# First version of a single-core, manually synchronised kernel for two pre-norm GNN blocks: index and window setup, LayerNorm, four gather and one-hot scatter passes, and the MLPs with BatchNorm

A Trainium2 kernel in raw Bass, reviewed for correctness before it was run.

## The reference

~~~python
import numpy as np
import jax
import jax.numpy as jnp
def _softmax(x, axis=-1):
    return jax.nn.softmax(x, axis=axis)
def _gelu(x):
    return jax.nn.gelu(x, approximate=True)
def _silu(x):
    return jax.nn.silu(x)
def _sigmoid(x):
    return jax.nn.sigmoid(x)
def _layernorm(x, axis=-1, eps=1e-05):
    m = jnp.mean(x, axis=axis, keepdims=True)
    v = jnp.var(x, axis=axis, keepdims=True)
    return (x - m) / jnp.sqrt(v + eps)
def _scatter_add(tgt, idx, src, axis=0):
    return tgt.at[idx].add(src)
def _segment_sum(src, seg, n):
    return jax.ops.segment_sum(src, seg, n)
kernel_name = 'mk_gnn_preln_d2_gnn_r8_997d68'
def setup_inputs(seed: int=0):
    np.random.seed(seed)
    _w = jnp.asarray
    def _rec_inputs():
        import jax
        import jax.numpy as jnp
        _gk = jax.random.key(seed)
        x = -0.000202 + 1 * jax.random.normal(jax.random.fold_in(_gk, 1), (6250, 128), jnp.float32)
        src = jax.random.randint(jax.random.fold_in(_gk, 2), (100000,), 0, 6250, jnp.int32)
        dst = jnp.minimum((6250 * jax.random.uniform(jax.random.fold_in(_gk, 3), (100000,)) ** 2.0).astype(jnp.int32), 49999)
        _o = jnp.argsort(dst, stable=True)
        src = src[_o]
        dst = dst[_o]
        edge_attr_128 = 7.68618e-05 + 1.00005 * jax.random.normal(jax.random.fold_in(_gk, 11), (100000, 128), jnp.float32)
        return (x, src, dst, edge_attr_128)
    x, src, dst, edge_attr_128 = _rec_inputs()
    def _L0_gnn_setup():
        import jax, jax.numpy as jnp
        import numpy as np
        N_NODES = 6250
        BN_EPS = 1e-05
        def _gine_layer(x, src, dst, edge_attr, W1l, b1l, gl, bl, W2l, b2l):
            msg = jax.nn.relu(x[src] + edge_attr)
            agg = jax.ops.segment_sum(msg, dst, num_segments=N_NODES)
            h = (x + agg) @ W1l + b1l
            mu = jnp.mean(h, axis=0)
            var = jnp.mean(jnp.square(h - mu), axis=0)
            h = (h - mu) * jax.lax.rsqrt(var + BN_EPS) * gl + bl
            h = jax.nn.relu(h)
            h = jax.nn.relu(h @ W2l + b2l)
            return jax.nn.relu(h)
        key = jax.random.key(seed)
        ks = jax.random.split(key, 10)
        n, e, d, L = (N_NODES, 62500, 128, 2)
        x = jax.random.normal(ks[0], (n, d), dtype=jnp.float32)
        edge_index = jax.random.randint(ks[1], (2, e), 0, n, dtype=jnp.int64)
        edge_attr = jax.random.normal(ks[2], (e, d), dtype=jnp.float32)
        W1 = jax.random.normal(ks[3], (L, d, d), dtype=jnp.float32) * 0.05
        b1 = jax.random.normal(ks[4], (L, d), dtype=jnp.float32) * 0.02
        gamma = 1.0 + 0.1 * jax.random.normal(ks[5], (L, d), dtype=jnp.float32)
        beta = 0.1 * jax.random.normal(ks[6], (L, d), dtype=jnp.float32)
        W2 = jax.random.normal(ks[7], (L, d, d), dtype=jnp.float32) * 0.05
        b2 = jax.random.normal(ks[8], (L, d), dtype=jnp.float32) * 0.02
        return {'x': x, 'edge_index': edge_index, 'edge_attr': edge_attr, 'W1': W1, 'b1': b1, 'gamma': gamma, 'beta': beta, 'W2': W2, 'b2': b2}
    _L0_gnn_all = _L0_gnn_setup()
    _L0_gnn_in = {k: v for k, v in _L0_gnn_all.items() if k in ('W1', 'b1', 'gamma', 'beta', 'W2', 'b2')}
    del _L0_gnn_all
    def _L1_gnn_setup():
        import jax, jax.numpy as jnp
        import numpy as np
        N_NODES = 6250
        N_EDGES = 100000
        D = 128
        def _gin_conv(x, edge_index, wA, bA, wB, bB, eps):
            src, dst = (edge_index[0], edge_index[1])
            agg = jax.ops.segment_sum(x[src], dst, num_segments=x.shape[0])
            h = (1.0 + eps) * x + agg
            h = jax.nn.relu(h @ wA.T + bA) @ wB.T + bB
            return h
        key = jax.random.key(seed)
        ks = jax.random.split(key, 8)
        std = 1.0 / np.sqrt(D)
        inp = {'features': jax.random.normal(ks[0], (N_NODES, D), dtype=jnp.float32), 'edge_index': jax.random.randint(ks[1], (2, N_EDGES), 0, N_NODES, dtype=jnp.int64), 'w1a': jax.random.normal(ks[2], (D, D), dtype=jnp.float32) * std, 'b1a': jnp.zeros((D,), dtype=jnp.float32), 'w1b': jax.random.normal(ks[3], (D, D), dtype=jnp.float32) * std, 'b1b': jnp.zeros((D,), dtype=jnp.float32), 'eps1': jnp.float32(0.0), 'w2a': jax.random.normal(ks[4], (D, D), dtype=jnp.float32) * std, 'b2a': jnp.zeros((D,), dtype=jnp.float32), 'w2b': jax.random.normal(ks[5], (D, D), dtype=jnp.float32) * std, 'b2b': jnp.zeros((D,), dtype=jnp.float32), 'eps2': jnp.float32(0.0)}
        return inp
    _L1_gnn_all = _L1_gnn_setup()
    _L1_gnn_in = {k: v for k, v in _L1_gnn_all.items() if k in ('w1a', 'b1a', 'w1b', 'b1b', 'eps1', 'w2a', 'b2a', 'w2b', 'b2b', 'eps2')}
    del _L1_gnn_all
    return {'x': x, 'src': src, 'dst': dst, 'edge_attr_128': edge_attr_128, 'L0_gnn_W1': _L0_gnn_in['W1'], 'L0_gnn_b1': _L0_gnn_in['b1'], 'L0_gnn_gamma': _L0_gnn_in['gamma'], 'L0_gnn_beta': _L0_gnn_in['beta'], 'L0_gnn_W2': _L0_gnn_in['W2'], 'L0_gnn_b2': _L0_gnn_in['b2'], 'L1_gnn_w1a': _L1_gnn_in['w1a'], 'L1_gnn_b1a': _L1_gnn_in['b1a'], 'L1_gnn_w1b': _L1_gnn_in['w1b'], 'L1_gnn_b1b': _L1_gnn_in['b1b'], 'L1_gnn_eps1': _L1_gnn_in['eps1'], 'L1_gnn_w2a': _L1_gnn_in['w2a'], 'L1_gnn_b2a': _L1_gnn_in['b2a'], 'L1_gnn_w2b': _L1_gnn_in['w2b'], 'L1_gnn_b2b': _L1_gnn_in['b2b'], 'L1_gnn_eps2': _L1_gnn_in['eps2']}
def reference(x, src, dst, edge_attr_128, L0_gnn_W1, L0_gnn_b1, L0_gnn_gamma, L0_gnn_beta, L0_gnn_W2, L0_gnn_b2, L1_gnn_w1a, L1_gnn_b1a, L1_gnn_w1b, L1_gnn_b1b, L1_gnn_eps1, L1_gnn_w2a, L1_gnn_b2a, L1_gnn_w2b, L1_gnn_b2b, L1_gnn_eps2):
    import jax
    import jax.numpy as jnp
    def _L0_gnn_ref(x, edge_index, edge_attr, W1, b1, gamma, beta, W2, b2):
        import jax, jax.numpy as jnp
        import numpy as np
        N_NODES = 6250
        BN_EPS = 1e-05
        def _gine_layer(x, src, dst, edge_attr, W1l, b1l, gl, bl, W2l, b2l):
            msg = jax.nn.relu(x[src] + edge_attr)
            agg = jax.ops.segment_sum(msg, dst, num_segments=N_NODES)
            h = (x + agg) @ W1l + b1l
            mu = jnp.mean(h, axis=0)
            var = jnp.mean(jnp.square(h - mu), axis=0)
            h = (h - mu) * jax.lax.rsqrt(var + BN_EPS) * gl + bl
            h = jax.nn.relu(h)
            h = jax.nn.relu(h @ W2l + b2l)
            return jax.nn.relu(h)
        src, dst = (edge_index[0], edge_index[1])
        L = W1.shape[0]
        for l in range(L):
            x = _gine_layer(x, src, dst, edge_attr, W1[l], b1[l], gamma[l], beta[l], W2[l], b2[l])
        return x
    def _L1_gnn_ref(features, edge_index, w1a, b1a, w1b, b1b, eps1, w2a, b2a, w2b, b2b, eps2):
        import jax, jax.numpy as jnp
        import numpy as np
        N_NODES = 6250
        N_EDGES = 100000
        D = 128
        def _gin_conv(x, edge_index, wA, bA, wB, bB, eps):
            src, dst = (edge_index[0], edge_index[1])
            agg = jax.ops.segment_sum(x[src], dst, num_segments=x.shape[0])
            h = (1.0 + eps) * x + agg
            h = jax.nn.relu(h @ wA.T + bA) @ wB.T + bB
            return h
        x = jax.nn.relu(_gin_conv(features, edge_index, w1a, b1a, w1b, b1b, eps1))
        x = _gin_conv(x, edge_index, w2a, b2a, w2b, b2b, eps2)
        return x
    edge_index = jnp.stack([src, dst])
    h = jnp.maximum(_layernorm(x, axis=-1), 0.0)
    x = x + _L0_gnn_ref(h, edge_index, edge_attr_128, L0_gnn_W1, L0_gnn_b1, L0_gnn_gamma, L0_gnn_beta, L0_gnn_W2, L0_gnn_b2)
    h = jnp.maximum(_layernorm(x, axis=-1), 0.0)
    x = x + _L1_gnn_ref(h, edge_index, L1_gnn_w1a, L1_gnn_b1a, L1_gnn_w1b, L1_gnn_b1b, L1_gnn_eps1, L1_gnn_w2a, L1_gnn_b2a, L1_gnn_w2b, L1_gnn_b2b, L1_gnn_eps2)
    return x
_drawn_inputs = setup_inputs
def setup_inputs(seed=0):
    import zlib
    import numpy as np
    out = dict(_drawn_inputs(seed))
    spreads = {'L1_gnn_b1a': (0.0, 0.8),
     'L1_gnn_b1b': (0.0, 0.447),
     'L1_gnn_b2a': (0.0, 0.8),
     'L1_gnn_b2b': (0.0, 0.8)}
    factors = {'edge_attr_128': 8.0,
     'L0_gnn_b1': 8.0,
     'L0_gnn_gamma': 6.108,
     'L0_gnn_beta': 2.954,
     'L0_gnn_b2': 3.635}
    for name, (base, spread) in spreads.items():
        noise = np.random.default_rng([zlib.crc32(name.encode()), seed]).standard_normal(out[name].shape)
        drawn = base * np.exp(spread * noise) if base else spread * noise
        out[name] = jnp.asarray(drawn.astype(out[name].dtype))
    for name, factor in factors.items():
        out[name] = (out[name] * factor).astype(out[name].dtype)
    return out
~~~

## The kernel

A first version; none has passed the check yet.

The kernel runs all four message-passing layers in one program, with explicit semaphores between the five engines. Edges are taken in 196 supertiles of 512. Rows are gathered by indirect DMA, and each sorted supertile is reduced by a one-hot matmul into a 128-column window that VectorE adds into a feature-major accumulator. Four slots let loading, gathering, summing, ReLU, matmul and window addition overlap. Between edge passes the MLPs run feature-major in groups of 512 columns, BatchNorm comes from `bn_stats`/`bn_aggr`, and transposes return rows to the DRAM node table.

~~~python
from contextlib import ExitStack
import concourse.bass as bass
from concourse import mybir
ALU = mybir.AluOpType
ACT = mybir.ActivationFunctionType
AX_X = mybir.AxisListType.X
F32 = mybir.dt.float32
I32 = mybir.dt.int32
P = 128
NODES = 6250
EDGES = 100000
D = 128
EPP = 4
SUP = P * EPP
SUPERS = -(-EDGES // SUP)
TAIL_START = EDGES - SUP
OVERLAP = SUPERS * SUP - EDGES
SLOTS = 4
TURNS = SUPERS // SLOTS
WIN = 128
BLOCKS = -(-NODES // P)
PADDED = BLOCKS * P
ACC = PADDED + WIN
GB = 4
GROUPS = -(-BLOCKS // GB)
FIRST = P
SECOND = SUPERS - FIRST
LAST_BLOCK = NODES - (BLOCKS - 1) * P
LN_EPS = 1e-5
BN_EPS = 1e-5
LAYERS = 4
assert SUPERS % SLOTS == 0 and OVERLAP % EPP == 0 and SECOND <= P
def group_blocks(g):
    return range(g * GB, min((g + 1) * GB, BLOCKS))
def group_cols(g):
    return g * GB * P, len(group_blocks(g)) * P
def real_cols(g):
    c0, n = group_cols(g)
    return min(n, NODES - c0)
def gnn_kernel(nc, x, src, dst, edge_attr, W1, b1, gamma, beta, W2, b2,
               w1a, b1a, w1b, b1b, eps1, w2a, b2a, w2b, b2b, eps2, out):
    with ExitStack() as ctx:
        ctx.enter_context(nc.allow_non_contiguous_dma(reason="columns of biases"))
        def sb(name, shape, dt=F32):
            return ctx.enter_context(nc.sbuf_tensor(name, shape, dt))
        def sem(name):
            return ctx.enter_context(nc.semaphore(name))
        table = nc.dram_tensor("node_table", [PADDED, D], F32, kind="Internal").ap()
        ident = sb("ident", [P, P])
        iota0 = sb("iota0", [P, WIN])
        w_first = sb("w_first", [P, LAYERS, D])
        w_second = sb("w_second", [P, LAYERS, D])
        w_rows = sb("w_rows", [P, 4, D])
        bias_first = sb("bias_first", [P, LAYERS])
        bias_second = sb("bias_second", [P, LAYERS])
        bn_gamma = sb("bn_gamma", [P, 2])
        bn_beta = sb("bn_beta", [P, 2])
        eps_col = sb("eps_col", [P, 2])
        one_eps = sb("one_eps", [P, 2])
        small_eps = sb("small_eps", [P, 1])
        raw = sb("raw", [P, 4, SUP], I32)
        flt = sb("flt", [P, 4, SUP])
        win_stat = sb("win_stat", [P, 2, 3])
        src_all = sb("src_all", [P, SUPERS + SLOTS, EPP], I32)
        loc_all = sb("loc_all", [P, SUPERS, EPP])
        base_f = sb("base_f", [1, SUPERS])
        spread_f = sb("spread_f", [1, 2])
        cur_base_f = sb("cur_base_f", [1, SUPERS])
        cur_base = sb("cur_base", [1, SUPERS], I32)
        cur_iota = sb("cur_iota", [P, WIN])
        rounds_i = sb("rounds_i", [1, 2], I32)
        rows_x = sb("rows_x", [P, BLOCKS, D])
        rows_h = sb("rows_h", [P, BLOCKS, D])
        acc = sb("acc", [P, ACC])
        hid = sb("hid", [P, PADDED])
        ln_stats = sb("ln_stats", [P, BLOCKS, 6])
        ln_mv = sb("ln_mv", [P, BLOCKS, 2])
        ln_rstd = sb("ln_rstd", [P, BLOCKS])
        bn_stats = sb("bn_stats", [P, GROUPS, 6])
        bn_mv = sb("bn_mv", [P, 2])
        bn_std = sb("bn_std", [P, 1])
        bn_scale = sb("bn_scale", [P, 1])
        bn_shift = sb("bn_shift", [P, 1])
        bn_tmp = sb("bn_tmp", [P, 1])
        idx = sb("idx", [P, SLOTS, EPP], I32)
        xg = sb("xg", [P, SLOTS, EPP, D])
        ea = sb("ea", [P, SLOTS, EPP, D])
        hot = sb("hot", [P, SLOTS, EPP, WIN])
        psW = ctx.enter_context(nc.psum_tensor("psW", [P, SLOTS, 512], F32))
        psG = ctx.enter_context(nc.psum_tensor("psG", [P, 4, 512], F32))
        params_loaded = sem("params_loaded")
        x_loaded = [sem(f"x_loaded{g}") for g in range(GROUPS)]
        src_loaded = sem("src_loaded")
        dst_loaded = sem("dst_loaded")
        consts_made = sem("consts_made")
        pad_cleared = sem("pad_cleared")
        weights_turned = sem("weights_turned")
        weights_ready = sem("weights_ready")
        src_float = sem("src_float")
        src_turned = sem("src_turned")
        src_ready = sem("src_ready")
        loc_float = sem("loc_float")
        loc_turned = sem("loc_turned")
        loc_ready = sem("loc_ready")
        stat_ready = sem("stat_ready")
        base_turned = sem("base_turned")
        rounds_ready = sem("rounds_ready")
        vec = sem("vec")
        ln_var_ready = sem("ln_var_ready")
        ln_std_ready = sem("ln_std_ready")
        normed = sem("normed")
        rows_ready = sem("rows_ready")
        table_written = sem("table_written")
        cols_turned = sem("cols_turned")
        cols_ready = sem("cols_ready")
        first_done = sem("first_done")
        hid_ready = sem("hid_ready")
        bn_var_ready = sem("bn_var_ready")
        bn_std_ready = sem("bn_std_ready")
        bn_ready = sem("bn_ready")
        act_ready = sem("act_ready")
        second_done = sem("second_done")
        next_ready = sem("next_ready")
        rows_turned = sem("rows_turned")
        acc_scaled = sem("acc_scaled")
        resid_ready = sem("resid_ready")
        round_step = sem("round_step")
        bn_step = sem("bn_step")
        out_written = sem("out_written")
        idx_ready = [sem(f"idx_ready{u}") for u in range(SLOTS)]
        gathered = [[sem(f"gathered{u}_{j}") for j in range(EPP)] for u in range(SLOTS)]
        ea_loaded = [sem(f"ea_loaded{u}") for u in range(SLOTS)]
        summed = [sem(f"summed{u}") for u in range(SLOTS)]
        reduced = [sem(f"reduced{u}") for u in range(SLOTS)]
        added = [sem(f"added{u}") for u in range(SLOTS)]
        msg_ready = [sem(f"msg_ready{u}") for u in range(SLOTS)]
        hot_ready = [sem(f"hot_ready{u}") for u in range(SLOTS)]
        table_b = table.rearrange("(b p) d -> p b d", p=P)
        LG = GROUPS
        PARAMS = 16 * (2 * 6 + 4 + 4 + 2)
        def turn_number(eng, rounds, layer, r, i):
            return eng.snap((rounds * layer + r) * TURNS + i + 1)
        block = ctx.enter_context(nc.Block())
        @block.sync
        def _(sp):
            half = FIRST * SUP
            for k, (arr, s) in enumerate(((src, src_loaded), (dst, dst_loaded))):
                sp.dma_start(raw[:, 2 * k, :], arr[0:half].rearrange("(s e) -> s e", e=SUP)).then_inc(s, 16)
                sp.dma_start(raw[0:SECOND - 1, 2 * k + 1, :],
                             arr[half:half + (SECOND - 1) * SUP].rearrange("(s e) -> s e", e=SUP)).then_inc(s, 16)
                sp.dma_start(raw[SECOND - 1:SECOND, 2 * k + 1, :],
                             arr[TAIL_START:EDGES].rearrange("(s e) -> s e", s=1)).then_inc(s, 16)
            sp.wait_ge(pad_cleared, 1)
            for g in range(GROUPS):
                b0, nb = g * GB, len(group_blocks(g))
                if g < GROUPS - 1:
                    sp.dma_start(rows_x[:, b0:b0 + nb, :],
                                 x[b0 * P:(b0 + nb) * P, :].rearrange("(b p) d -> p b d", p=P)).then_inc(x_loaded[g], 16)
                else:
                    sp.dma_start(rows_x[0:LAST_BLOCK, b0, :], x[b0 * P:NODES, :]).then_inc(x_loaded[g], 16)
            for l in range(2):
                sp.dma_start(w_first[:, l, :], W1[l]).then_inc(params_loaded, 16)
                sp.dma_start(w_second[:, l, :], W2[l]).then_inc(params_loaded, 16)
                for dst_col, a in ((bias_first[:, l:l + 1], b1), (bias_second[:, l:l + 1], b2),
                                   (bn_gamma[:, l:l + 1], gamma), (bn_beta[:, l:l + 1], beta)):
                    sp.dma_start(dst_col, a[l:l + 1, :].rearrange("o d -> d o")).then_inc(params_loaded, 16)
            for k, a in enumerate((w1a, w1b, w2a, w2b)):
                sp.dma_start(w_rows[:, k, :], a).then_inc(params_loaded, 16)
            for dst_col, a in ((bias_first[:, 2:3], b1a), (bias_second[:, 2:3], b1b),
                               (bias_first[:, 3:4], b2a), (bias_second[:, 3:4], b2b)):
                sp.dma_start(dst_col, a.rearrange("(d o) -> d o", o=1)).then_inc(params_loaded, 16)
            for k, a in enumerate((eps1, eps2)):
                sp.dma_start(eps_col[:, k:k + 1],
                             a.rearrange("(o e) -> o e", o=1).broadcast_to((P, 1))).then_inc(params_loaded, 16)
            def store_table(version):
                for g in range(GROUPS):
                    b0, nb = g * GB, len(group_blocks(g))
                    sp.wait_ge(rows_ready, version * LG + g + 1)
                    sp.dma_start(table_b[:, b0:b0 + nb, :], rows_h[:, b0:b0 + nb, :]).then_inc(table_written, 16)
            def load_supertile(u, n, first):
                sp.wait_ge(reduced[u], n)
                sp.dma_start(ea[:, u, :, :].rearrange("p j d -> p (j d)"),
                             edge_attr[bass.DynSlice(first, SUP), :].rearrange("(p j) d -> p (j d)", j=EPP)
                             ).then_inc(ea_loaded[u], 16)
            def load_edges(layer, rounds):
                with sp.Fori(0, rounds) as r:
                    with sp.Fori(0, TURNS - 1) as i:
                        n = turn_number(sp, rounds, layer, r, i)
                        for u in range(SLOTS):
                            load_supertile(u, n, (i * SLOTS + u) * SUP)
                    n = turn_number(sp, rounds, layer, r, TURNS - 1)
                    for u in range(SLOTS):
                        load_supertile(u, n, min(((TURNS - 1) * SLOTS + u) * SUP, TAIL_START))
            sp.wait_ge(rounds_ready, 1)
            rounds = sp.value_load(rounds_i[0:1, 0:1], min_val=1, max_val=BLOCKS)
            store_table(0)
            load_edges(0, rounds)
            store_table(1)
            load_edges(1, rounds)
            store_table(2)
            store_table(3)
            for g in range(GROUPS):
                b0, nb = g * GB, len(group_blocks(g))
                sp.wait_ge(rows_ready, LAYERS * LG + g + 1)
                if g < GROUPS - 1:
                    sp.dma_start(out[b0 * P:(b0 + nb) * P, :].rearrange("(b p) d -> p b d", p=P),
                                 rows_h[:, b0:b0 + nb, :]).then_inc(out_written, 16)
                else:
                    sp.dma_start(out[b0 * P:NODES, :], rows_h[0:LAST_BLOCK, b0, :]).then_inc(out_written, 16)
            sp.wait_ge(out_written, 16 * GROUPS)
        @block.gpsimd
        def _(pool):
            nc.gpsimd.memset(rows_x[:, BLOCKS - 1, :], 0.0).then_inc(pad_cleared, 1)
            nc.gpsimd.memset(acc[:, PADDED:ACC], 0.0).then_inc(consts_made, 1)
            nc.gpsimd.iota(iota0[:, :], pattern=[[1, WIN]], base=0, channel_multiplier=0,
                           allow_small_or_imprecise_dtypes=True).then_inc(consts_made, 1)
            nc.gpsimd.memset(small_eps[:, :], LN_EPS).then_inc(consts_made, 1)
            nc.gpsimd.memset(ident[:, :], 0.0).then_inc(consts_made, 1)
            pool.wait_ge(consts_made, 4)
            nc.gpsimd.affine_select(out=ident[:, :], in_=ident[:, :], compare_op=ALU.not_equal, fill=1.0,
                                    base=0, pattern=[[-1, P]], channel_multiplier=1).then_inc(consts_made, 1)
            pool.wait_ge(rounds_ready, 1)
            rounds = pool.value_load(rounds_i[0:1, 0:1], min_val=1, max_val=BLOCKS)
            for layer in range(LAYERS):
                pool.wait_ge(table_written, 16 * GROUPS * (layer + 1))
                with pool.Fori(0, rounds) as r:
                    with pool.Fori(0, TURNS) as i:
                        n = turn_number(pool, rounds, layer, r, i)
                        for u in range(SLOTS):
                            pool.wait_ge(idx_ready[u], n)
                            pool.wait_ge(summed[u] if layer < 2 else reduced[u], n)
                            for j in range(EPP):
                                nc.gpsimd.indirect_dma_start(
                                    xg[:, u, j, :], None, table,
                                    bass.IndirectOffsetOnAxis(ap=idx[:, u, j:j + 1], axis=0),
                                ).then_inc(gathered[u][j], 16)
        @block.scalar
        def _(act):
            for half in range(2):
                rows = (FIRST, SECOND)[half]
                act.wait_ge(src_turned, half + 1)
                act.copy(src_all[:, half * FIRST:half * FIRST + rows, :].rearrange("p s j -> p j s"),
                         psG[:, half, :].rearrange("p (j s) -> p j s", j=EPP)[:, :, 0:rows]).then_inc(src_ready, 1)
            act.wait_ge(src_ready, 2)
            act.copy(src_all[:, SUPERS:SUPERS + SLOTS, :], src_all[:, 0:SLOTS, :]).then_inc(src_ready, 1)
            for u in range(SLOTS):
                act.copy(idx[:, u, :], src_all[:, u, :]).then_inc(idx_ready[u], 1)
            def norm_rows(q, version):
                act.wait_ge(ln_var_ready, q + 1)
                act.activation(ln_rstd[:, :], ln_mv[:, :, 1], ACT.Sqrt, bias=small_eps[:, 0:1]).then_inc(ln_std_ready, 1)
                if version > 0:
                    act.wait_ge(table_written, 16 * LG * version)
                for g in range(GROUPS):
                    b = slice(g * GB, g * GB + len(group_blocks(g)))
                    act.wait_ge(normed, q * LG + g + 1)
                    act.activation(rows_h[:, b, :], rows_h[:, b, :], ACT.Relu).then_inc(rows_ready, 1)
                    if g >= 2:
                        turn_out(q, g - 2)
                for g in range(GROUPS - 2, GROUPS):
                    turn_out(q, g)
            def turn_out(q, g):
                c0, w = group_cols(g)
                act.wait_ge(cols_turned, q * LG + g + 1)
                if q == 0:
                    act.copy(acc[:, c0:c0 + w], psG[:, g % 4, 0:w]).then_inc(cols_ready, 1)
                else:
                    act.activation(acc[:, c0:c0 + w], psG[:, g % 4, 0:w], ACT.Copy,
                                   scale=one_eps[:, 0:1]).then_inc(cols_ready, 1)
            def edges(layer, rounds):
                with act.Fori(0, rounds) as r:
                    with act.Fori(0, TURNS) as i:
                        n = turn_number(act, rounds, layer, r, i)
                        nxt = act.snap(n + 1)
                        n16 = act.snap(n * 16)
                        for u in range(SLOTS):
                            if layer < 2:
                                act.wait_ge(summed[u], nxt)
                                act.activation(ea[:, u, :, :], ea[:, u, :, :], ACT.Relu).then_inc(msg_ready[u], 1)
                            else:
                                for j in range(EPP):
                                    act.wait_ge(gathered[u][j], n16)
                            s = act.snap(i * SLOTS + (u + SLOTS))
                            act.copy(idx[:, u, :], src_all[:, bass.DynSlice(s, 1), :].rearrange("p o j -> p (o j)")
                                     ).then_inc(idx_ready[u], 1)
            def mlp(layer):
                for g in range(GROUPS):
                    c0, w = group_cols(g)
                    act.wait_ge(first_done, layer * LG + g + 1)
                    act.activation(hid[:, c0:c0 + w], psG[:, g % 4, 0:w], ACT.Identity if layer < 2 else ACT.Relu,
                                   bias=bias_first[:, layer:layer + 1]).then_inc(hid_ready, 1)
                if layer < 2:
                    act.wait_ge(bn_var_ready, layer + 1)
                    act.activation(bn_std[:, :], bn_mv[:, 1:2], ACT.Sqrt, bias=small_eps[:, 0:1]).then_inc(bn_std_ready, 1)
                    act.wait_ge(bn_ready, layer + 1)
                    act.wait_ge(hid_ready, (layer + 1) * LG)
                    for g in range(GROUPS):
                        c0, w = group_cols(g)
                        act.activation(hid[:, c0:c0 + w], hid[:, c0:c0 + w], ACT.Relu, bias=bn_shift[:, 0:1],
                                       scale=bn_scale[:, 0:1]).then_inc(act_ready, 1)
                if layer in (0, 2):
                    version = (1, None, 3)[layer]
                    act.wait_ge(table_written, 16 * LG * version)
                    for g in range(GROUPS):
                        b0, nb = g * GB, len(group_blocks(g))
                        act.wait_ge(rows_turned, layer * LG + g + 1)
                        act.copy(rows_h[:, b0:b0 + nb, :], psG[:, g % 4, 0:nb * P].rearrange("p (b d) -> p b d", d=D)
                                 ).then_inc(rows_ready, 1)
            act.wait_ge(consts_made, 5)
            norm_rows(0, 0)
            act.wait_ge(weights_turned, 1)
            for k in range(4):
                dst_w = (w_first, w_second)[k % 2]
                act.copy(dst_w[:, 2 + k // 2, :], psG[:, 1, k * P:(k + 1) * P]).then_inc(weights_ready, 1)
            act.wait_ge(rounds_ready, 1)
            rounds = act.value_load(rounds_i[0:1, 0:1], min_val=1, max_val=BLOCKS)
            act.wait_ge(params_loaded, PARAMS)
            for layer in range(LAYERS):
                edges(layer, rounds)
                mlp(layer)
                if layer == 1:
                    norm_rows(1, 2)
        @block.vector
        def _(dve):
            steps = [0]
            def link(ins):
                steps[0] += 1
                ins.then_inc(vec, 1)
                dve.wait_ge(vec, steps[0])
            for u in range(SLOTS):
                dve.sem_inc(summed[u], 1)
                dve.sem_inc(added[u], 1)
            halves = ((0, FIRST), (1, SECOND))
            dve.wait_ge(src_loaded, 48)
            for h, rows in halves:
                nc.vector.tensor_copy(flt[0:rows, h, :], raw[0:rows, h, :]).then_inc(src_float, 1)
            dve.wait_ge(dst_loaded, 48)
            for h, rows in halves:
                f = flt[0:rows, 2 + h, :]
                st = win_stat[0:rows, h, :]
                link(nc.vector.tensor_copy(f, raw[0:rows, 2 + h, :]))
                link(nc.vector.tensor_reduce(st[:, 0:1], f, AX_X, ALU.min))
                link(nc.vector.tensor_reduce(st[:, 1:2], f, AX_X, ALU.max))
                nc.vector.tensor_tensor(st[:, 2:3], st[:, 1:2], st[:, 0:1], ALU.subtract).then_inc(stat_ready, 1)
                nc.vector.tensor_scalar(f, f, st[:, 0:1], None, ALU.subtract).then_inc(loc_float, 1)
            for h, rows in halves:
                dve.wait_ge(loc_turned, h + 1)
                nc.vector.tensor_copy(loc_all[:, h * FIRST:h * FIRST + rows, :].rearrange("p s j -> p j s"),
                                      psG[:, 2 + h, :].rearrange("p (j s) -> p j s", j=EPP)[:, :, 0:rows]
                                      ).then_inc(loc_ready, 1)
            dve.wait_ge(loc_ready, 2)
            link(nc.vector.memset(loc_all[0:OVERLAP // EPP, SUPERS - 1, :], -1.0))
            dve.wait_ge(base_turned, 1)
            nc.vector.tensor_copy(base_f[:, :], psW[0:1, 0, 0:SUPERS])
            link(nc.vector.tensor_reduce(spread_f[:, 0:1], psW[0:1, 1, 0:SUPERS], AX_X, ALU.max))
            link(nc.vector.tensor_scalar(spread_f[:, 1:2], spread_f[:, 0:1], float(WIN), None, ALU.add))
            link(nc.vector.tensor_copy(rounds_i[:, 1:2], spread_f[:, 1:2]))
            nc.vector.tensor_scalar(rounds_i[:, 0:1], rounds_i[:, 1:2], WIN.bit_length() - 1, None,
                                    ALU.arith_shift_right).then_inc(rounds_ready, 1)
            def norm_rows(q, version):
                for g in range(GROUPS):
                    if q == 0:
                        if g == 0:
                            dve.wait_ge(pad_cleared, 1)
                        dve.wait_ge(x_loaded[g], 16)
                    for b in group_blocks(g):
                        last = nc.vector.bn_stats(ln_stats[:, b, :], rows_x[:, b, :])
                link(last)
                for b in range(BLOCKS):
                    last = nc.vector.bn_aggr(ln_mv[:, b, :], ln_stats[:, b, :])
                last.then_inc(ln_var_ready, 1)
                dve.wait_ge(ln_std_ready, q + 1)
                link(nc.vector.reciprocal(ln_rstd[:, :], ln_rstd[:, :]))
                if version > 0:
                    dve.wait_ge(table_written, 16 * LG * version)
                for g in range(GROUPS):
                    for b in group_blocks(g):
                        last = nc.vector.tensor_scalar(rows_h[:, b, :], rows_x[:, b, :], ln_mv[:, b, 0:1],
                                                       ln_rstd[:, b:b + 1], ALU.subtract, ALU.mult)
                    last.then_inc(normed, 1)
            def edges(layer, rounds):
                link(nc.vector.tensor_copy(cur_base_f[:, :], base_f[:, :]))
                link(nc.vector.tensor_copy(cur_iota[:, :], iota0[:, :]))
                with dve.Fori(0, rounds) as r:
                    nc.vector.tensor_copy(cur_base[:, :], cur_base_f[:, :]).then_inc(round_step, 1)
                    passed = dve.snap((rounds * layer + r) * 3 + 1)
                    dve.wait_ge(round_step, passed)
                    with dve.Fori(0, TURNS) as i:
                        n = turn_number(dve, rounds, layer, r, i)
                        nxt = dve.snap(n + 1)
                        n16 = dve.snap(n * 16)
                        def add_window(u):
                            first = dve.value_load(cur_base[0:1, bass.DynSlice(i * SLOTS + u, 1)],
                                                   min_val=0, max_val=NODES)
                            dve.wait_ge(reduced[u], nxt)
                            dve.wait_ge(added[(u - 1) % SLOTS], nxt if u else n)
                            cols = acc[:, bass.DynSlice(first, WIN)]
                            nc.vector.tensor_tensor(cols, cols, psW[:, u, 0:WIN], ALU.add).then_inc(added[u], 1)
                        for u in range(SLOTS):
                            dve.wait_ge(reduced[u], n)
                            loc = loc_all[:, bass.DynSlice(i * SLOTS + u, 1), :].rearrange("p o j -> p (o j)")
                            nc.vector.tensor_tensor(
                                hot[:, u, :, :], cur_iota[:, :].unsqueeze(1).broadcast_to((P, EPP, WIN)),
                                loc.unsqueeze(2).broadcast_to((P, EPP, WIN)), ALU.is_equal).then_inc(hot_ready[u], 1)
                            if layer < 2:
                                for j in range(EPP):
                                    dve.wait_ge(gathered[u][j], n16)
                                dve.wait_ge(ea_loaded[u], n16)
                                nc.vector.tensor_tensor(ea[:, u, :, :], ea[:, u, :, :], xg[:, u, :, :],
                                                        ALU.add).then_inc(summed[u], 1)
                            if u > 0:
                                add_window(u - 1)
                        add_window(SLOTS - 1)
                    nc.vector.tensor_scalar(cur_base_f[:, :], cur_base_f[:, :], float(WIN), float(NODES),
                                            ALU.add, ALU.min).then_inc(round_step, 1)
                    nc.vector.tensor_scalar(cur_iota[:, :], cur_iota[:, :], float(WIN), None, ALU.add).then_inc(round_step, 1)
                    dve.wait_ge(round_step, dve.snap((rounds * layer + r) * 3 + 3))
            def mlp(layer, rounds):
                if layer < 2:
                    for g in range(GROUPS):
                        c0, _ = group_cols(g)
                        dve.wait_ge(hid_ready, layer * LG + g + 1)
                        last = nc.vector.bn_stats(bn_stats[:, g, :], hid[:, c0:c0 + real_cols(g)])
                    last.then_inc(bn_step, 1)
                    dve.wait_ge(bn_step, 5 * layer + 1)
                    nc.vector.bn_aggr(bn_mv[:, :], bn_stats[:, :, :].rearrange("p g k -> p (g k)")).then_inc(bn_var_ready, 1)
                    dve.wait_ge(bn_std_ready, layer + 1)
                    nc.vector.reciprocal(bn_tmp[:, :], bn_std[:, :]).then_inc(bn_step, 1)
                    dve.wait_ge(bn_step, 5 * layer + 2)
                    nc.vector.tensor_tensor(bn_scale[:, :], bn_tmp[:, :], bn_gamma[:, layer:layer + 1], ALU.mult).then_inc(bn_step, 1)
                    dve.wait_ge(bn_step, 5 * layer + 3)
                    nc.vector.tensor_tensor(bn_tmp[:, :], bn_mv[:, 0:1], bn_scale[:, :], ALU.mult).then_inc(bn_step, 1)
                    dve.wait_ge(bn_step, 5 * layer + 4)
                    nc.vector.tensor_tensor(bn_shift[:, :], bn_beta[:, layer:layer + 1], bn_tmp[:, :], ALU.subtract).then_inc(bn_ready, 1)
                for g in range(GROUPS):
                    c0, w = group_cols(g)
                    dve.wait_ge(second_done, layer * LG + g + 1)
                    b = bias_second[:, layer:layer + 1]
                    if layer < 3:
                        ins = nc.vector.tensor_scalar(acc[:, c0:c0 + w], psW[:, g % 4, 0:w], b, 0.0, ALU.add, ALU.max)
                    else:
                        ins = nc.vector.tensor_scalar(acc[:, c0:c0 + w], psW[:, g % 4, 0:w], b, None, ALU.add)
                    ins.then_inc(next_ready, 1)
                if layer == 1:
                    for g in range(GROUPS):
                        b0, nb = g * GB, len(group_blocks(g))
                        dve.wait_ge(rows_turned, layer * LG + g + 1)
                        nc.vector.tensor_tensor(rows_x[:, b0:b0 + nb, :], rows_x[:, b0:b0 + nb, :],
                                                psG[:, g % 4, 0:nb * P].rearrange("p (b d) -> p b d", d=D), ALU.add
                                                ).then_inc(resid_ready, 1)
                    dve.wait_ge(resid_ready, GROUPS)
                if layer == 2:
                    for g in range(GROUPS):
                        c0, w = group_cols(g)
                        dve.wait_ge(rows_turned, layer * LG + g + 1)
                        nc.vector.tensor_scalar(acc[:, c0:c0 + w], acc[:, c0:c0 + w], one_eps[:, 1:2], None,
                                                ALU.mult).then_inc(acc_scaled, 1)
                if layer == 3:
                    dve.wait_ge(table_written, 16 * LG * LAYERS)
                    for g in range(GROUPS):
                        b0, nb = g * GB, len(group_blocks(g))
                        dve.wait_ge(rows_turned, layer * LG + g + 1)
                        nc.vector.tensor_tensor(rows_h[:, b0:b0 + nb, :], rows_x[:, b0:b0 + nb, :],
                                                psG[:, g % 4, 0:nb * P].rearrange("p (b d) -> p b d", d=D), ALU.add
                                                ).then_inc(rows_ready, 1)
            norm_rows(0, 0)
            dve.wait_ge(params_loaded, PARAMS)
            for k in range(2):
                nc.vector.tensor_scalar(one_eps[:, k:k + 1], eps_col[:, k:k + 1], 1.0, None, ALU.add).then_inc(weights_ready, 1)
            dve.wait_ge(rounds_ready, 1)
            rounds = dve.value_load(rounds_i[0:1, 0:1], min_val=1, max_val=BLOCKS)
            for layer in range(LAYERS):
                if layer in (0, 2):
                    dve.wait_ge(cols_ready, (layer // 2 + 1) * LG)
                    dve.wait_ge(consts_made, 5)
                elif layer == 1:
                    dve.wait_ge(next_ready, 1 * LG)
                else:
                    dve.wait_ge(acc_scaled, LG)
                edges(layer, rounds)
                mlp(layer, rounds)
                if layer == 1:
                    norm_rows(1, 2)
        @block.tensor
        def _(pe):
            for u in range(SLOTS):
                pe.sem_inc(reduced[u], 1)
            pe.wait_ge(consts_made, 5)
            def turn_indices(tables, ready, bank0, done):
                for h, rows in ((0, FIRST), (1, SECOND)):
                    pe.wait_ge(ready, h + 1)
                    for j in range(EPP):
                        last = nc.tensor.transpose(psG[:, bank0 + h, j * P:j * P + rows],
                                                   flt[0:rows, tables + h, j::EPP], ident[0:rows, 0:rows])
                    last.then_inc(done, 1)
            turn_indices(0, src_float, 0, src_turned)
            turn_indices(2, loc_float, 2, loc_turned)
            pe.wait_ge(stat_ready, 2)
            for h, rows in ((0, FIRST), (1, SECOND)):
                for k, col in ((0, 0), (1, 2)):
                    last = nc.tensor.matmul(psW[0:1, k, h * FIRST:h * FIRST + rows], win_stat[0:rows, h, col:col + 1],
                                            ident[0:rows, 0:rows], start=(h == 0), stop=True, skip_group_check=True)
            last.then_inc(base_turned, 1)
            pe.wait_ge(loc_ready, 2)
            pe.wait_ge(src_ready, 2)
            def turn_rows(q):
                for g in range(GROUPS):
                    pe.wait_ge(rows_ready, (0, 2)[q] * LG + g + 1)
                    if g >= 4:
                        pe.wait_ge(cols_ready, q * LG + g - 3)
                    for k, b in enumerate(group_blocks(g)):
                        last = nc.tensor.transpose(psG[:, g % 4, k * P:(k + 1) * P], rows_h[:, b, :], ident[:, :])
                    last.then_inc(cols_turned, 1)
            def edges(layer, rounds):
                with pe.Fori(0, rounds) as r:
                    with pe.Fori(0, TURNS) as i:
                        n = turn_number(pe, rounds, layer, r, i)
                        n16 = pe.snap(n * 16)
                        for u in range(SLOTS):
                            pe.wait_ge(added[u], n)
                            pe.wait_ge(hot_ready[u], n)
                            if layer < 2:
                                pe.wait_ge(msg_ready[u], n)
                            for j in range(EPP):
                                if layer >= 2:
                                    pe.wait_ge(gathered[u][j], n16)
                                msg = ea if layer < 2 else xg
                                last = nc.tensor.matmul(psW[:, u, 0:WIN], msg[:, u, j, :], hot[:, u, j, :],
                                                        start=(j == 0), stop=(j == EPP - 1))
                            last.then_inc(reduced[u], 1)
            def mlp(layer, rounds):
                for u in range(SLOTS):
                    pe.wait_ge(added[u], pe.snap(rounds * ((layer + 1) * TURNS) + 1))
                for g in range(GROUPS):
                    c0, w = group_cols(g)
                    if g >= 4:
                        pe.wait_ge(hid_ready, layer * LG + g - 3)
                    nc.tensor.matmul(psG[:, g % 4, 0:w], w_first[:, layer, :], acc[:, c0:c0 + w],
                                     start=True, stop=True).then_inc(first_done, 1)
                for g in range(GROUPS):
                    c0, w = group_cols(g)
                    pe.wait_ge(act_ready if layer < 2 else hid_ready, layer * LG + g + 1)
                    if g >= 4:
                        pe.wait_ge(next_ready, layer * LG + g - 3)
                    nc.tensor.matmul(psW[:, g % 4, 0:w], w_second[:, layer, :], hid[:, c0:c0 + w],
                                     start=True, stop=True).then_inc(second_done, 1)
                for g in range(GROUPS):
                    pe.wait_ge(next_ready, layer * LG + g + 1)
                    if g >= 4:
                        pe.wait_ge({0: rows_ready, 1: resid_ready, 2: rows_ready, 3: rows_ready}[layer],
                                   {0: 1, 1: 0, 2: 3, 3: 4}[layer] * LG + g - 3)
                    elif layer >= 2:
                        pe.wait_ge(hid_ready, (layer + 1) * LG)
                    for k, b in enumerate(group_blocks(g)):
                        last = nc.tensor.transpose(psG[:, g % 4, k * P:(k + 1) * P], acc[:, b * P:(b + 1) * P], ident[:, :])
                    last.then_inc(rows_turned, 1)
            turn_rows(0)
            pe.wait_ge(params_loaded, PARAMS)
            pe.wait_ge(cols_ready, LG)
            for k in range(4):
                last = nc.tensor.transpose(psG[:, 1, k * P:(k + 1) * P], w_rows[:, k, :], ident[:, :])
            last.then_inc(weights_turned, 1)
            pe.wait_ge(weights_ready, 6)
            pe.wait_ge(rounds_ready, 1)
            rounds = pe.value_load(rounds_i[0:1, 0:1], min_val=1, max_val=BLOCKS)
            for layer in range(LAYERS):
                edges(layer, rounds)
                mlp(layer, rounds)
                if layer == 1:
                    turn_rows(1)
_INS = ['x', 'src', 'dst', 'edge_attr_128', 'L0_gnn_W1', 'L0_gnn_b1', 'L0_gnn_gamma', 'L0_gnn_beta', 'L0_gnn_W2',
        'L0_gnn_b2', 'L1_gnn_w1a', 'L1_gnn_b1a', 'L1_gnn_w1b', 'L1_gnn_b1b', 'L1_gnn_eps1', 'L1_gnn_w2a',
        'L1_gnn_b2a', 'L1_gnn_w2b', 'L1_gnn_b2b', 'L1_gnn_eps2']
def kernel(**inputs):
    import numpy as _np
    import concourse.bacc as _bacc
    from concourse import mybir as _mybir
    from concourse.bass_utils import run_bass_kernel_spmd as _run
    nc = _bacc.Bacc("TRN2", target_bir_lowering=False, num_devices=1)
    arrays, args = {}, []
    for name in _INS:
        a = _np.ascontiguousarray(_np.atleast_1d(_np.asarray(inputs[name])))
        arrays[f"in_{name}_dram"] = a
        args.append(nc.dram_tensor(f"in_{name}_dram", a.shape, _mybir.dt.from_np(a.dtype), kind="ExternalInput").ap())
    out = nc.dram_tensor("out_dram", (NODES, D), F32, kind="ExternalOutput").ap()
    gnn_kernel(nc, *args, out)
    r = _run(nc, [arrays], core_ids=[0])
    return r.results[0]["out_dram"]
~~~

## The check

The check is the build for the chip, then a run in the instruction-level simulator with its race detector on. The run must end, and the outputs must be finite and agree with the reference within bounds. The ways it can end:

A. it passes
B. a data race: two accesses to the same memory (SBUF, PSUM or DRAM) that nothing orders, a PSUM bank conflict among them
C. a semaphore race: a wait that different increments can meet, or an increment or clear that is not ordered with a wait and can change what the wait sees
D. deadlock or hang: instructions wait on each other for ever, whether the build finds the cycle, the simulator stops, or the run times out
E. NaN or inf turns up in an output or on the way
F. wrong values: finite, but they differ from the reference by more than the check allows
G. a read of memory that was never written or still holds another tile's data, or an access out of bounds
H. the build refuses the kernel: no space, an operand or instruction that the hardware rules do not allow, or a check of the builder such as low-precision accumulation
I. the chip stops the program with an error

## The review, before the run

**Sizes.** SUPERS=196, TURNS=49, BLOCKS=49, GROUPS=13, OVERLAP=352. SBUF comes to about 160 KB per partition. psW and psG take four banks each, eight in all. About 100 semaphores are used.

**Index setup: safe.** `flt[0:rows, tables + h, j::EPP]` puts edge 4p+j on partition p, which matches the `(p j) d` load of `edge_attr`. The tail supertile starts at 99488. Its 352 repeated edges are partitions 0–87, set to -1. The stat matmuls use `start=(h == 0)`: the second half writes fresh columns whose written-bits the first half cleared, so it overwrites. Supertile spread is about 64 u, so `rounds` is 1. Windows end by 6250+128=6378, inside ACC=6400.

**Edge slots: safe.**
- `reduced`, `summed` and `added` start at 1 and gain one per turn in each layer that uses them, so waits at `n` and `nxt` match.
- ea: SP waits `reduced[u]` ≥ n. DVE waits `ea_loaded` ≥ n16. ACT waits `summed` ≥ nxt. PE waits `msg_ready` ≥ n.
- xg and idx: the gather waits `idx_ready` ≥ n and `summed`/`reduced` ≥ n. idx is rewritten only after its gathers land. Each (u, j) has its own DMA semaphore.
- psW: PE waits `added[u]` ≥ n. Window additions are chained by `added[(u - 1) % SLOTS]`.
- `round_step` gains three per round, and its waits use a factor of 3.

**PSUM reuse in the MLPs: safe.** psG is guarded by `hid_ready`, `cols_ready`, `rows_ready` or `resid_ready` at g-3, and psW by `next_ready` at g-3. Across layers, reuse is ordered through the table, the gathers and `added`.

**Table and rows_h: safe.** `rows_ready` reaches 13, 26, 39, 52 and 65. `table_written` is waited only at full multiples of 208.

**Same-engine order.** DVE chains use `link` or a step semaphore. The spare `src_all` columns have no direct wait at 3, but later ACT increments and cross-engine waits order them, given in-order completion.

**Numerics and unwritten reads.** Padding rows are zeroed, BatchNorm reads 106 real columns in the last group, and the wA.T weights are transposed. The formulas match the reference.

**Least trust: `bn_step` in the DVE `mlp`.** The increments in one layer are:
1. the last `bn_stats`, `last.then_inc(bn_step, 1)`;
2. the `reciprocal` into `bn_tmp`;
3. the multiply into `bn_scale`;
4. the multiply into `bn_tmp`.

The fifth instruction, the subtract into `bn_shift`, increments `bn_ready` instead. `bn_aggr` increments `bn_var_ready`. That makes four per layer, while every wait has the base `5*layer`.

Layer 0 has base 0: waits at 1, 2, 3 and 4 are met by values 1 to 4.

Layer 1 starts at 4, and its `bn_stats` raises the value to 5. The next line is `dve.wait_ge(bn_step, 5 * layer + 1)`, which asks for 6. No other line increments `bn_step`, and the later increments on DVE lie behind this wait. DVE stops for good.

The other engines then stop too:
- ACT waits for `bn_var_ready` ≥ 2, whose `bn_aggr` is never issued.
- PE, past its first matmuls, waits for `act_ready` ≥ 14 with 13 present.
- SP in `store_table(2)` waits for `rows_ready` ≥ 27 with 26 present.
- Pool waits for `table_written` ≥ 624 with 416 present.

This does not depend on data or timing: layer 1 always runs. Layer 0 and the layer 1 edge pass show no unordered access, so nothing at run time should be reported before the stop. The remaining risk is a builder refusal, for example over `ACT.Copy` with a pointer scale or the integer shift.

A 1%, B 4%, C 2%, D 86%, E 1%, F 1%, G 1%, H 4%, I 0%.

Forecast: D.

## The result

The version deadlocked.

~~~text
DeadlockException: Deadlock detected!
simulate(): machine quiescent with 34 timeline(s) still parked — deadlock:
  core 0 I-1036: parked on SemWait { wait: SyncWait { sync_type: semaphore, id: 139, ant_name: Some("bn_var_ready"), wait_mode: sem_ge_imm, wait_value: Some(2), wait_reg: None }, receive_overhead_ns: 8 }
  core 0 I-1038: parked on DeviceAcquire { device: Engine { engine: Activation, component: WAIT_STAGE }, role: OTHER, parts: DeviceParts { mask: 65535, mode: 0 } }
  core 0 I-2014: parked on SemWait { wait: SyncWait { sync_type: semaphore, id: 149, ant_name: Some("bn_step"), wait_mode: sem_ge_imm, wait_value: Some(6), wait_reg: None }, receive_overhead_ns: 7 }
  core 0 I-2016: parked on DeviceAcquire { device: Engine { engine: DVE, component: WAIT_STAGE }, role: OTHER, parts: DeviceParts { mask: 65535, mode: 0 } }
  core 0 I-2018: parked on DeviceAcquire { device: Engine { engine: DVE, component: WAIT_STAGE }, role: OTHER, parts: DeviceParts { mask: 65535, mode: 0 } }
  core 0 I-2020: parked on DeviceAcquire { device: Engine { engine: DVE, component: WAIT_STAGE }, role: OTHER, parts: DeviceParts { mask: 65535, mode: 0 } }
  core 0 I-2022: parked on DeviceAcquire { device: Engine { engine: DVE, component: WAIT_STAGE }, role: OTHER, parts: DeviceParts { mask: 65535, mode: 0 } }
  core 0 I-2024: parked on DeviceAcquire { device: Engine { engine: DVE, component: WAIT_STAGE }, role: OTHER, parts: DeviceParts { mask: 65535, mode: 0 } }
  core 0 I-2026: parked on DeviceAcquire { device: Engine { engine: DVE, component: WAIT_STAGE }, role: OTHER, parts: DeviceParts { mask: 65535, mode: 0 } }
  core 0 I-2028: parked on DeviceAcquire { device: Engine { engine: DVE, component: WAIT_STAGE }, role: OTHER, parts: DeviceParts { mask: 65535, mode: 0 } }
  core 0 I-2030: parked on DeviceAcquire { device: Engine { engine: DVE, component: WAIT_STAGE }, role: OTHER, parts: DeviceParts { mask: 65535, mode: 0 } }
  core 0 I-2038: parked on DeviceAcquire { device: Engine { engine: DVE, component: ISSUE_QUEUE }, role: OTHER, parts: DeviceParts { mask: 65535, mode: 0 } }
  core 0 I-3029: parked on DeviceAcquire { device: Engine { engine: PE, component: WAIT_STAGE }, role: OTHER, parts: DeviceParts { mask: 65535, mode: 0 } }
  core 0 I-3029: parked on SemWait { wait: SyncWait { sync_type: semaphore, id: 142, ant_name: Some("act_ready"), wait_mode: sem_ge_imm, wait_value: Some(14), wait_reg: None }, receive_overhead_ns: 29 }
  core 0 I-3031: parked on DeviceAcquire { device: Engine { engine: PE, comp
~~~

## The repair

A later version passed the same check. Against the failing version:

~~~diff
--- before.py
+++ after.py
@@ -125,6 +125,8 @@
         acc_scaled = sem("acc_scaled")
         resid_ready = sem("resid_ready")
         round_step = sem("round_step")
+        slots_opened = sem("slots_opened")
+        rounds_opened = sem("rounds_opened")
         bn_step = sem("bn_step")
         out_written = sem("out_written")
         idx_ready = [sem(f"idx_ready{u}") for u in range(SLOTS)]
@@ -138,8 +140,8 @@
         table_b = table.rearrange("(b p) d -> p b d", p=P)
         LG = GROUPS
         PARAMS = 16 * (2 * 6 + 4 + 4 + 2)
-        def turn_number(eng, rounds, layer, r, i):
-            return eng.snap((rounds * layer + r) * TURNS + i + 1)
+        def turns_before(eng, rounds, layer, r):
+            return eng.snap((rounds * layer + r) * TURNS)
         block = ctx.enter_context(nc.Block())
         @block.sync
         def _(sp):
@@ -184,11 +186,12 @@
                              ).then_inc(ea_loaded[u], 16)
             def load_edges(layer, rounds):
                 with sp.Fori(0, rounds) as r:
+                    before = turns_before(sp, rounds, layer, r)
                     with sp.Fori(0, TURNS - 1) as i:
-                        n = turn_number(sp, rounds, layer, r, i)
+                        n = sp.snap(before + i + 1)
                         for u in range(SLOTS):
                             load_supertile(u, n, (i * SLOTS + u) * SUP)
-                    n = turn_number(sp, rounds, layer, r, TURNS - 1)
+                    n = sp.snap(before + TURNS)
                     for u in range(SLOTS):
                         load_supertile(u, n, min(((TURNS - 1) * SLOTS + u) * SUP, TAIL_START))
             sp.wait_ge(rounds_ready, 1)
@@ -224,11 +227,13 @@
             for layer in range(LAYERS):
                 pool.wait_ge(table_written, 16 * GROUPS * (layer + 1))
                 with pool.Fori(0, rounds) as r:
+                    before = turns_before(pool, rounds, layer, r)
                     with pool.Fori(0, TURNS) as i:
-                        n = turn_number(pool, rounds, layer, r, i)
+                        n = pool.snap(before + i + 1)
                         for u in range(SLOTS):
                             pool.wait_ge(idx_ready[u], n)
                             pool.wait_ge(summed[u] if layer < 2 else reduced[u], n)
+                            pool.sem_inc(slots_opened, 1)
                             for j in range(EPP):
                                 nc.gpsimd.indirect_dma_start(
                                     xg[:, u, j, :], None, table,
@@ -268,8 +273,9 @@
                                    scale=one_eps[:, 0:1]).then_inc(cols_ready, 1)
             def edges(layer, rounds):
                 with act.Fori(0, rounds) as r:
+                    before = turns_before(act, rounds, layer, r)
                     with act.Fori(0, TURNS) as i:
-                        n = turn_number(act, rounds, layer, r, i)
+                        n = act.snap(before + i + 1)
                         nxt = act.snap(n + 1)
                         n16 = act.snap(n * 16)
                         for u in range(SLOTS):
@@ -384,8 +390,10 @@
                     nc.vector.tensor_copy(cur_base[:, :], cur_base_f[:, :]).then_inc(round_step, 1)
                     passed = dve.snap((rounds * layer + r) * 3 + 1)
                     dve.wait_ge(round_step, passed)
+                    dve.sem_inc(rounds_opened, 1)
+                    before = turns_before(dve, rounds, layer, r)
                     with dve.Fori(0, TURNS) as i:
-                        n = turn_number(dve, rounds, layer, r, i)
+                        n = dve.snap(before + i + 1)
                         nxt = dve.snap(n + 1)
                         n16 = dve.snap(n * 16)
                         def add_window(u):
@@ -421,15 +429,15 @@
                         dve.wait_ge(hid_ready, layer * LG + g + 1)
                         last = nc.vector.bn_stats(bn_stats[:, g, :], hid[:, c0:c0 + real_cols(g)])
                     last.then_inc(bn_step, 1)
-                    dve.wait_ge(bn_step, 5 * layer + 1)
+                    dve.wait_ge(bn_step, 4 * layer + 1)
                     nc.vector.bn_aggr(bn_mv[:, :], bn_stats[:, :, :].rearrange("p g k -> p (g k)")).then_inc(bn_var_ready, 1)
                     dve.wait_ge(bn_std_ready, layer + 1)
                     nc.vector.reciprocal(bn_tmp[:, :], bn_std[:, :]).then_inc(bn_step, 1)
-                    dve.wait_ge(bn_step, 5 * layer + 2)
+                    dve.wait_ge(bn_step, 4 * layer + 2)
                     nc.vector.tensor_tensor(bn_scale[:, :], bn_tmp[:, :], bn_gamma[:, layer:layer + 1], ALU.mult).then_inc(bn_step, 1)
-                    dve.wait_ge(bn_step, 5 * layer + 3)
+                    dve.wait_ge(bn_step, 4 * layer + 3)
                     nc.vector.tensor_tensor(bn_tmp[:, :], bn_mv[:, 0:1], bn_scale[:, :], ALU.mult).then_inc(bn_step, 1)
-                    dve.wait_ge(bn_step, 5 * layer + 4)
+                    dve.wait_ge(bn_step, 4 * layer + 4)
                     nc.vector.tensor_tensor(bn_shift[:, :], bn_beta[:, layer:layer + 1], bn_tmp[:, :], ALU.subtract).then_inc(bn_ready, 1)
                 for g in range(GROUPS):
                     c0, w = group_cols(g)
@@ -512,8 +520,9 @@
                     last.then_inc(cols_turned, 1)
             def edges(layer, rounds):
                 with pe.Fori(0, rounds) as r:
+                    before = turns_before(pe, rounds, layer, r)
                     with pe.Fori(0, TURNS) as i:
-                        n = turn_number(pe, rounds, layer, r, i)
+                        n = pe.snap(before + i + 1)
                         n16 = pe.snap(n * 16)
                         for u in range(SLOTS):
                             pe.wait_ge(added[u], n)
~~~

## Which parts matter

Each of these was run through the same check:

- only the part of the repair at lines 128 to 128 (from `bn_step = sem("bn_step")`) of the failing version: deadlocked, as before

## Why

**The fault.** `bn_step` orders the short VectorE chain that turns batch statistics into a scale and a shift. Its waits count five increments per layer, but the code makes four.

In `mlp` with `layer < 2`, VectorE issues these in order:
- the last `bn_stats`: `last.then_inc(bn_step, 1)`;
- `bn_aggr`, which raises `bn_var_ready`;
- `reciprocal`, which raises `bn_step`;
- the multiply into `bn_scale`, which raises `bn_step`;
- the multiply into `bn_tmp`, which raises `bn_step`;
- the subtract into `bn_shift`, which raises `bn_ready`.

The waits use the base `5 * layer`. In layer 0 that base is zero, so waits for 1, 2, 3 and 4 meet values 1 to 4, and the error does not show.

Layer 1 begins with `bn_step` at 4. Its `bn_stats` raises it to 5. The next line, `dve.wait_ge(bn_step, 5 * layer + 1)`, asks for 6. The next increment in code order is the `reciprocal`, which stands behind that wait and behind `bn_aggr` in the same VectorE stream. No other engine raises `bn_step`, so VectorE waits for an increment that only its own later code could make.

**The message.** I-2014 is parked on `bn_step` with `wait_value: Some(6)`, which is 5·1+1.

I-1036 is parked on `bn_var_ready` for 2. That is ScalarE in layer 1, ahead of its BatchNorm activations. The holder is `bn_aggr`, directly after the stuck VectorE wait.

I-3029 is parked on `act_ready` for 14, which is 1·13+0+1. That is TensorE before its first second-stage matmul of layer 1. The holder is a ScalarE activation that stands after the `bn_var_ready` wait.

The entries parked on `WAIT_STAGE` or `ISSUE_QUEUE` wait for a place on an engine, not for a semaphore; I-3029 is listed once for each. The print is cut off, so the state of SyncE and GpSimd cannot be read from it.

**The repair.** The four changes from `5 * layer` to `4 * layer` remove the fault. Layer 1 now waits for 5, 6, 7 and 8. Each number equals the increments that precede the wait in code order. The waits still stand between the same steps, so this is a cure and not a silenced check.

The other changes do not touch this wait:
- `turns_before` splits one expression in two. `(rounds * layer + r) * TURNS` plus `i + 1` gives the same turn numbers.
- `slots_opened` and `rounds_opened` are incremented, but no line waits on them. The run with only the part at line 128, which declares them, deadlocked as before.

**What is not settled.** The four constant changes alone were not run. The deadlock stopped the failing version in layer 1, so nothing shows how its layers 2 and 3 would have fared. Only the whole repair is known to pass. Why it also adds two semaphores that nothing waits on, and whether the check needs them or the split turn number, cannot be told from the runs.

## On a chip

It would hang on a chip too: VectorE waits for a semaphore value that only instructions behind the wait could produce. The Trainium skill, "Debugging Trainium Hangs", lists unsatisfiable semaphore waits among the causes of kernel-level hangs and describes the execution timeout that ends such a run; the rest follows from the code, and no chip run is shown.

## The review in hindsight

The review was right. The deciding step was to list the `bn_step` increments of one layer, find four, and set them against the base of the waits: "Layer 1 starts at 4, and its `bn_stats` raises the value to 5." It carried the count into the second layer, where a base error first shows. The tool confirmed three of its predicted numbers: `bn_step` at 6, `bn_var_ready` at 2 and `act_ready` at 14. Its SyncE and GpSimd predictions fall outside the printed part of the message.

There is one small flaw. It calls the subtract "The fifth instruction" and then brings in `bn_aggr` separately; with `bn_aggr` counted, the subtract is the sixth. The count of increments is not affected.

## What to carry to other kernels

When a semaphore is reused across layers with a wait such as `k * layer + c`, count the increments one layer really makes and compare the total with k. Layer 0 hides a wrong k because the base is zero, so work out the numbers for the second trip. In a chain where some instructions signal a different semaphore, count what is added to this one, by `then_inc` or `sem_inc`, rather than the instructions.
